# A change to a kernel

A Trainium2 kernel in Tile. Each change is traced through the code before it is run; then its result is given, and at the end why.

## The kernel

This version passes the check below.

~~~python
from contextlib import ExitStack
import numpy as np
import concourse.bass as bass
import concourse.tile as tile
from concourse import mybir
from concourse._compat import with_exitstack
from concourse.masks import make_identity
F32 = mybir.dt.float32
BF16 = mybir.dt.bfloat16
AF = mybir.ActivationFunctionType
ALU = mybir.AluOpType
AX = mybir.AxisListType
PSUM = bass.MemoryType.PSUM
DRAM = bass.MemoryType.DRAM
P = 128
C = 64
D8 = 8
HID = 128
R = 32
NBLK = P // R
NEG = -1.0e30
EPS = 1e-3
KWS = [0, 64] + list(range(1, 64))
NKW = len(KWS)
CH = 8
MLP_STEPS = 20
NORM_FROM = 20
def dft_tables():
    n = np.arange(P)
    kw = np.array(KWS)
    ang = 2.0 * np.pi * (np.outer(n, kw) % P) / P
    rw = np.stack([np.cos(ang), -np.sin(ang), -np.cos(ang)], axis=2).reshape(P, 3 * NKW)
    full = 2.0 * np.pi * (np.outer(n, n) % P) / P
    cos, sin = np.cos(full), np.sin(full)
    k = np.arange(64)
    back = 2.0 * np.pi * (np.outer(k, n) % P) / P
    re = 2.0 * np.cos(back) / P
    re[0] = 1.0 / P
    im = -2.0 * np.sin(back) / P
    im[0] = np.where(n % 2 == 0, 1.0, -1.0) / P
    idw = np.concatenate([re, im], axis=0)
    out = np.concatenate([rw, cos, sin, cos / P, sin / P, -sin / P, idw], axis=1)
    return np.ascontiguousarray(out.astype(np.float32))
TBL_W = 3 * NKW + 6 * P
def attention(tc, nc, x, w_q, b_q, w_k, b_k, w_v, b_v, gamma, x2):
    NB = x.shape[0]
    with ExitStack() as ctx:
        const = ctx.enter_context(tc.tile_pool(name="a_const", bufs=1))
        xpool = ctx.enter_context(tc.tile_pool(name="a_x", bufs=8))
        big = ctx.enter_context(tc.tile_pool(name="a_big", bufs=1))
        p2 = ctx.enter_context(tc.tile_pool(name="a_p2", bufs=2))
        p4 = ctx.enter_context(tc.tile_pool(name="a_p4", bufs=4))
        ps_e = ctx.enter_context(tc.tile_pool(name="a_pse", bufs=2, space=PSUM))
        ps_m = ctx.enter_context(tc.tile_pool(name="a_psm", bufs=4, space=PSUM))
        ident = const.tile([P, P], F32, tag="ident", name="ident")
        make_identity(nc, ident)
        identb = const.tile([P, P], BF16, tag="identb", name="identb")
        nc.vector.tensor_copy(identb, ident)
        negb = const.tile([P, P], BF16, tag="negb", name="negb")
        nc.vector.tensor_scalar_mul(negb, ident, NEG)
        wq = const.tile([P, 64], F32, tag="wq", name="wq")
        wk = const.tile([P, 64], F32, tag="wk", name="wk")
        bq = const.tile([P, 1], F32, tag="bq", name="bq")
        bk = const.tile([P, 1], F32, tag="bk", name="bk")
        wv = const.tile([P, 2, C + 1], F32, tag="wv", name="wv")
        bv = const.tile([P, 2, C + 1], F32, tag="bv", name="bv")
        gam = const.tile([P, 1], F32, tag="gam", name="gam")
        nc.gpsimd.memset(wq, 0.0)
        nc.gpsimd.memset(wk, 0.0)
        nc.gpsimd.memset(wv, 0.0)
        nc.gpsimd.memset(bv, 1.0)
        nc.gpsimd.memset(bq, 0.0)
        nc.gpsimd.memset(bk, 1.0)
        nc.sync.dma_start(out=gam, in_=gamma.unsqueeze(0).to_broadcast([P, 1]))
        for s in range(2):
            nc.sync.dma_start(out=wq[64 * s : 64 * s + 64, 32 * s : 32 * s + D8], in_=w_q)
            nc.sync.dma_start(out=wk[64 * s : 64 * s + 64, 32 * s : 32 * s + D8], in_=w_k)
            nc.sync.dma_start(out=wv[64 * s : 64 * s + 64, s, 0:C], in_=w_v)
            nc.sync.dma_start(out=bv[:, s, 0:C], in_=b_v.unsqueeze(0).to_broadcast([P, C]))
        for q in range(4):
            nc.sync.dma_start(out=bq[32 * q : 32 * q + D8, :], in_=b_q.unsqueeze(1))
            nc.sync.dma_start(out=bk[32 * q : 32 * q + D8, :], in_=b_k.unsqueeze(1))
        nc.vector.tensor_scalar_mul(wv, wv, gam)
        for s in range(2):
            nc.vector.tensor_scalar_mul(bv[:, s, 0:C], bv[:, s, 0:C], gam)
        wv2 = wv.rearrange("p s c -> p (s c)")
        bv2 = bv.rearrange("p s c -> p (s c)")
        def load(task):
            b, way, blk = task
            xb = xpool.tile([P, R, C], F32, tag="xb", name="xb")
            lo = blk * R
            if way == "H":
                nc.sync.dma_start(out=xb, in_=x[b, :, lo : lo + R, :])
            else:
                nc.sync.dma_start(out=xb, in_=x[b, lo : lo + R, :, :].rearrange("h w c -> w h c"))
            return xb
        class Block:
            pass
        def stage1(xb, mneg):
            s = Block()
            s.qt = p2.tile([P, 8, P], F32, tag="qt", name="qt")
            s.kt = p2.tile([P, 8, P], F32, tag="kt", name="kt")
            s.v = p2.tile([P, R, C + 1], F32, tag="v", name="v")
            xts = {}
            for ic in range(2):
                for g in range(2):
                    jc = 2 * g + ic
                    tp = ps_m.tile([P, 4, P], F32, tag="mm", name="tp")
                    for jj in range(4):
                        r = 2 * (4 * jc + jj)
                        nc.tensor.transpose(
                            tp[:, jj, :], xb[:, r : r + 2, :].rearrange("p s c -> p (s c)"), ident
                        )
                    xt = p4.tile([P, 4, P], F32, tag="xt", name="xt")
                    nc.vector.tensor_copy(xt, tp)
                    xts[g] = xt
                    yield s
                    vps = ps_e.tile([P, 2, 512], F32, tag="e", name="vps")
                    for jj in range(4):
                        o = (jj % 2) * 130
                        nc.tensor.matmul(
                            vps[:, jj // 2, o : o + 130], lhsT=xt[:, jj, :], rhs=wv2, start=True, stop=True
                        )
                    nc.vector.tensor_tensor(
                        s.v[:, 8 * jc : 8 * jc + 8, :].rearrange("p (a b s) c -> p a b (s c)", a=2, b=2),
                        vps[:, :, 0:260].rearrange("p a (b z) -> p a b z", b=2),
                        bv2.unsqueeze(1).unsqueeze(1).to_broadcast([P, 2, 2, 130]),
                        ALU.add,
                    )
                    yield s
                for w_, b_, t_ in ((wq, bq, s.qt), (wk, bk, s.kt)):
                    pq = ps_m.tile([P, 512], F32, tag="mm", name="pq")
                    for g in range(2):
                        nc.tensor.matmul(
                            pq[64 * g : 64 * g + 64, :],
                            lhsT=w_,
                            rhs=xts[g].rearrange("p j w -> p (j w)"),
                            start=True,
                            stop=True,
                        )
                    nc.scalar.activation(
                        t_[:, 4 * ic : 4 * ic + 4, :].rearrange("p i w -> p (i w)"), pq, AF.Identity, bias=b_
                    )
                yield s
            for q in range(4):
                e = ps_e.tile([P, 8, P], F32, tag="e", name="e1")
                rows = slice(32 * q, 32 * q + D8)
                for i in range(8):
                    nc.tensor.matmul(
                        e[:, i, :], lhsT=s.qt[rows, i, :], rhs=s.kt[rows, i, :], start=True, stop=True
                    )
                nc.vector.tensor_reduce(
                    mneg.rearrange("p (g i s) -> p g s i", g=2, s=2)[:, q // 2, q % 2, :],
                    e,
                    AX.X,
                    ALU.max,
                    negate=True,
                )
                yield s
            mt = ps_m.tile([R, P], F32, tag="mm", name="mt")
            nc.tensor.transpose(mt, mneg, ident)
            mts = p2.tile([R, P], F32, tag="mts", name="mts")
            nc.scalar.copy(mts, mt)
            for q in range(4):
                nc.scalar.dma_start(
                    out=s.qt[32 * q + D8 : 32 * q + D8 + 1, :, :],
                    in_=mts[16 * (q // 2) + q % 2 : 16 * (q // 2) + 16 : 2, :],
                )
            yield s
        def stage2(s, y, masked):
            yv = y.rearrange("p (g i s) c -> p g s i c", g=2, s=2)
            pend = []
            def values(q, att):
                for a in range(2):
                    yp = ps_m.tile([P, 4, C + 1], F32, tag="mm", name="yp")
                    for j in range(4):
                        i = 4 * a + j
                        r = 2 * (8 * (q // 2) + i) + q % 2
                        nc.tensor.matmul(yp[:, j, :], lhsT=att[:, i, :], rhs=s.v[:, r, :], start=True, stop=True)
                    nc.vector.tensor_copy(yv[:, q // 2, q % 2, 4 * a : 4 * a + 4, :], yp)
            for q in range(4):
                e = ps_e.tile([P, 8, P], F32, tag="e", name="e2")
                rows = slice(32 * q, 32 * q + D8 + 1)
                for a in range(2):
                    if masked:
                        nc.tensor.matmul(
                            e[:, 4 * a : 4 * a + 4, :],
                            lhsT=negb,
                            rhs=identb.unsqueeze(1).to_broadcast([P, 4, P]),
                            start=True,
                            stop=False,
                        )
                    for j in range(4):
                        i = 4 * a + j
                        nc.tensor.matmul(
                            e[:, i, :],
                            lhsT=s.kt[rows, i, :],
                            rhs=s.qt[rows, i, :],
                            start=not masked,
                            stop=j == 3 or not masked,
                        )
                att = p4.tile([P, 8, P], F32, tag="att", name="att", bufs=3)
                nc.scalar.activation(att, e, AF.Exp)
                if pend:
                    values(*pend.pop())
                pend.append((q, att))
                yield
            values(*pend.pop())
            yield
        tasks = [(b, way, blk) for b in range(NB) for way in "HW" for blk in range(NBLK)]
        loaded = {}
        state = {}
        img = {}
        def fetch(n):
            if n < len(tasks):
                loaded[n] = load(tasks[n])
        def begin(n):
            b, way, blk = tasks[n]
            if way == "H":
                if blk == 0:
                    o = img[b] = Block()
                    o.mh = p2.tile([P, P], F32, tag="mh", name="mh")
                    o.ah = p2.tile([P, P], F32, tag="ah", name="ah")
                    o.xs = []
                mneg = img[b].mh[:, blk * R : blk * R + R]
            else:
                mneg = p2.tile([P, R], F32, tag="mw", name="mw")
            xb = loaded.pop(n)
            for s in stage1(xb, mneg):
                state[n] = s
                s.mneg, s.xb = mneg, xb
                yield
        def end(n):
            b, way, blk = tasks[n]
            s = state.pop(n)
            o = img[b]
            if way == "H":
                if blk == 0:
                    o.yh = big.tile([P, P, C + 1], F32, tag="yh", name="yh")
                yield from stage2(s, o.yh[:, blk * R : blk * R + R, :], True)
                if blk == NBLK - 1:
                    o.mht = p2.tile([P, P], F32, tag="mht", name="mht")
                    o.dht = p2.tile([P, P], F32, tag="dht", name="dht")
                    for src, dst in ((o.mh, o.mht), (o.yh[:, :, C], o.dht)):
                        tp = ps_m.tile([P, P], F32, tag="mm", name="tpm")
                        nc.tensor.transpose(tp, src, ident)
                        nc.scalar.copy(dst, tp)
                yield
                return
            y = p2.tile([P, R, C + 1], F32, tag="yw", name="yw")
            yield from stage2(s, y, False)
            o.xs.append(s.xb)
            cols = slice(blk * R, blk * R + R)
            mh, mw, dh, dw = o.mht[:, cols], s.mneg, o.dht[:, cols], y[:, :, C]
            t = p2.tile([P, 5, R], F32, tag="tsm", name="tsm")
            nc.vector.tensor_tensor(t[:, 0, :], mh, mw, ALU.min)
            nc.vector.tensor_tensor(t[:, 1, :], t[:, 0, :], mh, ALU.subtract)
            nc.vector.tensor_tensor(t[:, 2, :], t[:, 0, :], mw, ALU.subtract)
            nc.scalar.activation(t[:, 1:3, :], t[:, 1:3, :], AF.Exp)
            nc.vector.tensor_tensor(t[:, 3, :], dh, t[:, 1, :], ALU.mult)
            nc.vector.tensor_tensor(t[:, 4, :], dw, t[:, 2, :], ALU.mult)
            nc.vector.tensor_tensor(t[:, 0, :], t[:, 3, :], t[:, 4, :], ALU.add)
            nc.vector.reciprocal(t[:, 0, :], t[:, 0, :])
            nc.vector.tensor_tensor(o.ah[:, cols], t[:, 1, :], t[:, 0, :], ALU.mult)
            nc.vector.tensor_tensor(t[:, 2, :], t[:, 2, :], t[:, 0, :], ALU.mult)
            nc.vector.tensor_tensor(
                y[:, :, 0:C], y[:, :, 0:C], t[:, 2, :].unsqueeze(2).to_broadcast([P, R, C]), ALU.mult
            )
            nc.gpsimd.tensor_tensor(s.xb, s.xb, y[:, :, 0:C], ALU.add)
            yield
            if blk == NBLK - 1:
                for c0 in range(0, C, 4):
                    tp = ps_m.tile([P, 4, P], F32, tag="mm", name="tpy")
                    for c in range(4):
                        nc.tensor.transpose(tp[:, c, :], o.yh[:, :, c0 + c], ident)
                    tm = p2.tile([P, 4, P], F32, tag="tm", name="tm")
                    nc.vector.tensor_tensor(
                        tm, tp, o.ah.unsqueeze(1).to_broadcast([P, 4, P]), ALU.mult
                    )
                    for k, xb in enumerate(o.xs):
                        xv = xb[:, :, c0 : c0 + 4].rearrange("p h c -> p c h")
                        nc.gpsimd.tensor_tensor(xv, xv, tm[:, :, k * R : k * R + R], ALU.add)
                    yield
                for k, xb in enumerate(o.xs):
                    nc.gpsimd.dma_start(out=x2[b][:, k * R : k * R + R, :], in_=xb)
                img.pop(b)
                yield
        for n in range(3):
            fetch(n)
        for _ in begin(0):
            pass
        for n in range(len(tasks)):
            fetch(n + 3)
            parts = [end(n)]
            if n + 1 < len(tasks):
                parts.insert(0, begin(n + 1))
            while parts:
                parts = [g for g in parts if next(g, StopIteration) is not StopIteration]
def mixer(tc, nc, x2, tbl, prm, out):
    NB = out.shape[0]
    (g1, b1, g2, b2, w_te, b_te, w_fc, b_fc, w_tp, b_tp, w_fe, b_fe, w_dw, b_dw, w_fp, b_fp) = prm
    HW = float(P * P)
    with ExitStack() as ctx:
        const = ctx.enter_context(tc.tile_pool(name="m_const", bufs=1))
        ps_f = ctx.enter_context(tc.tile_pool(name="m_psf", bufs=2, space=PSUM))
        ps_m = ctx.enter_context(tc.tile_pool(name="m_psm", bufs=4, space=PSUM))
        ident = const.tile([P, P], F32, tag="ident", name="m_ident")
        make_identity(nc, ident)
        tb = const.tile([P, TBL_W], F32, tag="tb", name="tb")
        nc.sync.dma_start(out=tb, in_=tbl)
        rw = tb[:, 0 : 3 * NKW]
        cos, sin, cosn, sinn, nsinn, idw = (
            tb[:, 3 * NKW + P * i : 3 * NKW + P * i + P] for i in range(6)
        )
        wplus = const.tile([P, 2 * HID], F32, tag="wplus", name="wplus")
        wminus = const.tile([P, 2 * HID], F32, tag="wminus", name="wminus")
        dc = const.tile([1, 2 * HID], F32, tag="dc", name="dc")
        bfc = const.tile([P, 2], F32, tag="bfc", name="bfc")
        wtp = const.tile([P, C], F32, tag="wtp", name="wtp")
        wtpn = const.tile([P, C], F32, tag="wtpn", name="wtpn")
        btp = const.tile([1, C], F32, tag="btp", name="btp")
        e0 = const.tile([1, P], F32, tag="e0", name="e0")
        wfe = const.tile([P, 2, HID], F32, tag="wfe", name="wfe")
        bfe = const.tile([P, 1], F32, tag="bfe", name="bfe")
        wdw = const.tile([P, 9], F32, tag="wdw", name="wdw")
        bdw = const.tile([P, 1], F32, tag="bdw", name="bdw")
        wfp = const.tile([P, C], F32, tag="wfp", name="wfp")
        bfp = const.tile([P, C], F32, tag="bfp", name="bfp")
        mhalf = const.tile([P, CH], F32, tag="mhalf", name="mhalf")
        nc.gpsimd.memset(mhalf, -0.5)
        with tc.tile_pool(name="m_prep", bufs=1) as prep:
            wte = prep.tile([C, HID], F32, tag="wte", name="wte")
            wfc = prep.tile([P, 2, 2 * HID], F32, tag="wfc", name="wfc")
            col = prep.tile([C, 4], F32, tag="col", name="col")
            bte = prep.tile([P, 1], F32, tag="bte", name="bte")
            bfe0 = prep.tile([P, 1], F32, tag="bfe0", name="bfe0")
            wfr = prep.tile([C, HID], F32, tag="wfr", name="wfr")
            nc.sync.dma_start(out=wte, in_=w_te)
            nc.sync.dma_start(out=wfc, in_=w_fc.rearrange("(s p) d -> p s d", p=P))
            for n, v in enumerate((g1, b1, g2, b2)):
                nc.sync.dma_start(out=col[:, n : n + 1], in_=v.unsqueeze(1))
            nc.sync.dma_start(out=bte, in_=b_te.unsqueeze(1))
            nc.sync.dma_start(out=bfe0, in_=b_fe.unsqueeze(1))
            nc.sync.dma_start(out=wfr, in_=w_fe)
            nc.sync.dma_start(out=bfc, in_=b_fc.rearrange("(s p) -> p s", p=P))
            nc.sync.dma_start(out=wtp, in_=w_tp)
            nc.sync.dma_start(out=btp, in_=b_tp.unsqueeze(0))
            nc.sync.dma_start(out=wdw, in_=w_dw.rearrange("a b o d -> d (a b o)"))
            nc.sync.dma_start(out=bdw, in_=b_dw.unsqueeze(1))
            nc.sync.dma_start(out=wfp, in_=w_fp)
            nc.sync.dma_start(out=bfp, in_=b_fp.unsqueeze(0).to_broadcast([P, C]))
            nc.gpsimd.memset(wfe, 0.0)
            for s in range(2):
                nc.sync.dma_start(out=wfe[64 * s : 64 * s + 64, s, :], in_=w_fe)
            g2c = prep.tile([P, 1], F32, tag="g2c", name="g2c")
            for s in range(2):
                nc.sync.dma_start(out=g2c[64 * s : 64 * s + 64, :], in_=g2.unsqueeze(1))
            nc.vector.tensor_scalar_mul(wfe, wfe, g2c)
            nc.gpsimd.memset(e0, 0.0)
            nc.gpsimd.memset(e0[:, 0:1], HW)
            nc.vector.tensor_scalar_mul(wtpn, wtp, -0.5)
            nc.vector.tensor_scalar_mul(wtp, wtp, 0.5)
            pv = ps_m.tile([P, 2], F32, tag="mm", name="pv")
            nc.tensor.matmul(pv[:, 0:1], lhsT=wte, rhs=col[:, 1:2], start=True, stop=True)
            nc.tensor.matmul(pv[:, 1:2], lhsT=wfr, rhs=col[:, 3:4], start=True, stop=True)
            u = prep.tile([P, 1], F32, tag="u", name="u")
            nc.vector.tensor_scalar(u, pv[:, 0:1], bte, HW, ALU.add, ALU.mult)
            nc.vector.tensor_scalar(bfe, pv[:, 1:2], bfe0, None, ALU.add)
            pd = ps_m.tile([1, 2 * HID], F32, tag="mm", name="pd")
            nc.tensor.matmul(pd, lhsT=u, rhs=wfc[:, 0, :], start=True, stop=True)
            nc.vector.tensor_copy(dc, pd)
            nc.vector.tensor_scalar_mul(wte, wte, col[:, 0:1])
            pt = ps_m.tile([P, C], F32, tag="mm", name="pt")
            nc.tensor.transpose(pt, wte, ident[0:C, 0:C])
            wtt = prep.tile([P, C], F32, tag="wtt", name="wtt")
            nc.vector.tensor_copy(wtt, pt)
            pw = ps_m.tile([P, 2 * HID], F32, tag="mm", name="pw")
            for s in range(2):
                nc.tensor.matmul(
                    pw[64 * s : 64 * s + 64, :], lhsT=wtt, rhs=wfc[:, s, :], start=True, stop=True
                )
            nc.vector.tensor_copy(wplus, pw)
            nc.vector.tensor_copy(wminus[0:64, :], pw[0:64, :])
            nc.vector.tensor_scalar_mul(wminus[64:128, :], pw[64:128, :], -1.0)
        xnp = ctx.enter_context(tc.tile_pool(name="m_xn", bufs=1))
        xp = ctx.enter_context(tc.tile_pool(name="m_x", bufs=2))
        big = ctx.enter_context(tc.tile_pool(name="m_big", bufs=1))
        p2 = ctx.enter_context(tc.tile_pool(name="m_p2", bufs=2))
        def norm(xo, xi, n):
            st = p2.tile([P, 3, CH], F32, tag="st", name="st", bufs=4)
            nc.vector.tensor_reduce(st[:, 0, 0:n], xi, AX.X, ALU.add)
            nc.vector.tensor_scalar_mul(st[:, 0, 0:n], st[:, 0, 0:n], 1.0 / C)
            nc.gpsimd.tensor_tensor(
                xo, xi, st[:, 0, 0:n].unsqueeze(2).to_broadcast([P, n, C]), ALU.subtract
            )
            sq = p2.tile([P, CH, C], F32, tag="sq", name="sq")
            nc.scalar.activation(sq[:, 0:n, :], xo, AF.Square)
            nc.vector.tensor_reduce(st[:, 1, 0:n], sq[:, 0:n, :], AX.X, ALU.add)
            nc.vector.tensor_scalar(st[:, 1, 0:n], st[:, 1, 0:n], 1.0 / C, EPS, ALU.mult, ALU.add)
            nc.gpsimd.tensor_tensor(st[:, 2, 0:n], st[:, 1, 0:n], mhalf[:, 0:n], ALU.pow)
            nc.gpsimd.tensor_tensor(
                xo, xo, st[:, 2, 0:n].unsqueeze(2).to_broadcast([P, n, C]), ALU.mult
            )
        images = {}
        def load_norm(b):
            xn = xnp.tile([P, P, C], F32, tag="xn", name="xn")
            nc.sync.dma_start(out=xn, in_=x2[b])
            images[b] = {"xn": xn}
            for h in range(0, P, CH):
                norm(xn[:, h : h + CH, :], xn[:, h : h + CH, :], CH)
                yield
        groups = [KWS[0:2]] + [KWS[k : k + 4] for k in range(2, NKW, 4)]
        halves = [groups[:9], groups[9:]]
        def fourier(b):
            im = images[b]
            xn = im["xn"]
            gt = big.tile([P, 2, 64, C], F32, tag="gt", name="gt")
            for half_groups in halves:
                place = {k: n for n, k in enumerate(k for g in half_groups for k in g)}
                nk = 3 * len(place)
                first = 3 * KWS.index(half_groups[0][0])
                at = big.tile([P, 34, 3, C], F32, tag="at", name="at")
                atv = at.rearrange("p k t c -> p (k t) c")
                for c0 in range(0, C, 4):
                    aps = ps_m.tile([P, 4, P], F32, tag="mm", name="aps")
                    for c in range(4):
                        nc.tensor.matmul(
                            aps[:, c, 0:nk], lhsT=xn[:, :, c0 + c], rhs=rw[:, first : first + nk],
                            start=True, stop=True,
                        )
                    dst = atv[:, 0:nk, c0 : c0 + 4].rearrange("p k c -> p c k")
                    if (c0 // 4) % 2:
                        nc.scalar.copy(dst, aps[:, :, 0:nk])
                    else:
                        nc.vector.tensor_copy(dst, aps[:, :, 0:nk])
                    if c0 % 16 == 12:
                        yield
                pend_fc, pend_tp = None, None
                for g in half_groups + [None, None]:
                    nxt = None
                    if g is not None:
                        fps = ps_m.tile([P, 4, P], F32, tag="mm", name="fps")
                        for n, k in enumerate(g):
                            a = at[:, place[k]]
                            nc.tensor.matmul(
                                fps[:, n, :], lhsT=a[:, 0:2, :].rearrange("p t c -> p (t c)"), rhs=cos,
                                start=True, stop=False,
                            )
                            nc.tensor.matmul(
                                fps[:, n, :], lhsT=a[:, 1:3, :].rearrange("p t c -> p (t c)"), rhs=sin,
                                start=False, stop=True,
                            )
                        f = p2.tile([P, 4, P], F32, tag="f", name="f")
                        nc.scalar.copy(f[:, 0 : len(g), :], fps[:, 0 : len(g), :])
                        nxt = (g, f)
                    tp_next = None
                    if pend_fc is not None:
                        gg, f = pend_fc
                        n = len(gg) * P
                        fv = f.rearrange("p k h -> p (k h)")[:, 0:n]
                        gs = []
                        for half in range(2):
                            ps = ps_f.tile([P, 2, 512], F32, tag="fc", name="fcps")
                            cols = slice(half * HID, half * HID + HID)
                            for sgn, w in enumerate((wplus, wminus)):
                                mean = gg[0] == 0
                                nc.tensor.matmul(
                                    ps[:, sgn, 0:n], lhsT=w[:, cols], rhs=fv, start=True, stop=not mean
                                )
                                if mean:
                                    nc.tensor.matmul(
                                        ps[:, sgn, 0:1], lhsT=dc[:, cols], rhs=ident[0:1, 0:1],
                                        start=False, stop=True,
                                    )
                            gl = p2.tile([P, 2, 512], F32, tag="gl%d" % half, name="gl")
                            nc.scalar.activation(
                                gl[:, :, 0:n], ps[:, :, 0:n], AF.Gelu, bias=bfc[:, half : half + 1]
                            )
                            nc.gpsimd.tensor_tensor(
                                gl[:, 0, 0:n], gl[:, 0, 0:n], gl[:, 1, 0:n],
                                ALU.add if half == 0 else ALU.subtract,
                            )
                            gs.append(gl)
                        tp_next = (gg, gs)
                    if pend_tp is not None:
                        gg, (gr, gi) = pend_tp
                        gps = ps_m.tile([P, 4, 2, C], F32, tag="mm", name="gps")
                        if gg[0] == 0:
                            nc.tensor.matmul(gps[:, 0, 0, :], lhsT=gr[:, 0, 0:P], rhs=wtp, start=True, stop=False)
                            nc.tensor.matmul(gps[:, 0, 0, :], lhsT=gi[:, 0, P : 2 * P], rhs=wtpn, start=False, stop=False)
                            nc.tensor.matmul(gps[:, 0, 0, :], lhsT=e0, rhs=btp, start=False, stop=True)
                            nc.tensor.matmul(gps[:, 0, 1, :], lhsT=gi[:, 0, 0:P], rhs=wtp, start=True, stop=False)
                            nc.tensor.matmul(gps[:, 0, 1, :], lhsT=gr[:, 0, P : 2 * P], rhs=wtp, start=False, stop=True)
                            k0, n = 0, 1
                        else:
                            k0, n = gg[0], len(gg)
                            for j in range(n):
                                for t, src in enumerate((gr, gi)):
                                    nc.tensor.matmul(
                                        gps[:, j, t, :], lhsT=src[:, 0, j * P : j * P + P], rhs=wtp,
                                        start=True, stop=True,
                                    )
                        nc.scalar.copy(
                            gt[:, :, k0 : k0 + n, :].rearrange("p t k c -> p k t c"), gps[:, 0:n, :, :]
                        )
                    pend_fc, pend_tp = nxt, tp_next
                    yield
            xs = im["x1"] = []
            for s in range(2):
                xt = xp.tile([P, 64, C], F32, tag="x1", name="x1")
                nc.sync.dma_start(out=xt, in_=x2[b][:, 64 * s : 64 * s + 64, :])
                xs.append(xt)
            for c0 in range(0, C, 4):
                yps = ps_m.tile([P, 4, P], F32, tag="mm", name="yps")
                for c in range(4):
                    gr, gi = gt[:, 0, :, c0 + c], gt[:, 1, :, c0 + c]
                    both = gt.rearrange("p t k c -> p (t k) c")[:, :, c0 + c]
                    nc.tensor.matmul(yps[:, c, :], lhsT=both, rhs=cosn, start=True, stop=False)
                    nc.tensor.matmul(yps[0:64, c, :], lhsT=gi, rhs=nsinn, start=False, stop=True)
                    nc.tensor.matmul(yps[64:128, c, :], lhsT=gr, rhs=sinn, start=False, stop=True)
                ys = p2.tile([P, 4, P], F32, tag="ys", name="ys")
                nc.scalar.copy(ys, yps)
                dps = ps_m.tile([P, 4, P], F32, tag="mm", name="dps")
                nc.tensor.matmul(
                    dps.rearrange("p c h -> p (c h)"), lhsT=idw, rhs=ys.rearrange("p c h -> p (c h)"),
                    start=True, stop=True,
                )
                for s in range(2):
                    xv = xs[s][:, :, c0 : c0 + 4].rearrange("p h c -> p c h")
                    nc.vector.tensor_tensor(xv, dps[:, :, 64 * s : 64 * s + 64], xv, ALU.add)
                yield
        def lines(xs, lo, hi):
            for s in range(2):
                a, z = max(lo, 64 * s), min(hi, 64 * s + 64)
                if a < z:
                    yield a - lo, xs[s][:, a - 64 * s : z - 64 * s, :]
        def mlp(b):
            xs = images.pop(b)["x1"]
            def expand(k, prev):
                xc = p2.tile([P, CH, C], F32, tag="xc", name="xc")
                (_, rows), = lines(xs, k * CH, k * CH + CH)
                norm(xc, rows, CH)
                tp = ps_m.tile([P, 4, P], F32, tag="mm", name="tpn")
                for j in range(4):
                    nc.tensor.transpose(
                        tp[:, j, :], xc[:, 2 * j : 2 * j + 2, :].rearrange("p s c -> p (s c)"), ident
                    )
                xt = p2.tile([P, 4, P], F32, tag="xtn", name="xtn")
                nc.scalar.copy(xt, tp)
                h2 = p2.tile([P, CH + 3, P + 2], F32, tag="h2", name="h2")
                nc.gpsimd.memset(h2[:, :, 0:1], 0.0)
                nc.gpsimd.memset(h2[:, :, P + 1 : P + 2], 0.0)
                if k == 0:
                    nc.gpsimd.memset(h2[:, 0:2, :], 0.0)
                else:
                    nc.scalar.copy(h2[:, 0:2, 1 : P + 1], prev[:, CH : CH + 2, 1 : P + 1])
                if k == P // CH - 1:
                    nc.gpsimd.memset(h2[:, CH + 2 : CH + 3, :], 0.0)
                for s in range(2):
                    hp = ps_m.tile([P, 4, P], F32, tag="mm", name="hp")
                    nc.tensor.matmul(
                        hp.rearrange("p j w -> p (j w)"), lhsT=wfe[:, s, :],
                        rhs=xt.rearrange("p j w -> p (j w)"), start=True, stop=True,
                    )
                    nc.scalar.activation(
                        h2[:, 2 : CH + 2, :].rearrange("p (j s) w -> p s j w", s=2)[:, s, :, 1 : P + 1],
                        hp, AF.Identity, bias=bfe,
                    )
                return h2
            def shrink(k, h2):
                last = k == P // CH - 1
                for i0, i1 in ([(1, CH)] if k == 0 else [(0, CH), (CH, CH + 1)] if last else [(0, CH)]):
                    n = i1 - i0
                    r0 = k * CH - 1 + i0
                    acc = p2.tile([P, CH, P], F32, tag="acc", name="acc")
                    av = acc[:, 0:n, :]
                    for t in range(9):
                        dy, dx = t // 3, t % 3
                        src = h2[:, i0 + dy : i1 + dy, dx : dx + P]
                        if t == 0:
                            nc.scalar.activation(av, src, AF.Identity, bias=bdw, scale=wdw[:, 0:1])
                        else:
                            nc.vector.scalar_tensor_tensor(
                                out=av, in0=src, scalar=wdw[:, t : t + 1], in1=av, op0=ALU.mult, op1=ALU.add
                            )
                    nc.scalar.activation(av, av, AF.Gelu)
                    op = ps_m.tile([P, CH, C], F32, tag="mm", name="op")
                    for i in range(n):
                        nc.tensor.matmul(op[:, i, :], lhsT=acc[:, i, :], rhs=wfp, start=True, stop=True)
                    ot = p2.tile([P, CH, C], F32, tag="ot", name="ot")
                    for o, rows in lines(xs, r0, r0 + n):
                        m = rows.shape[1]
                        nc.gpsimd.tensor_tensor(
                            ot[:, o : o + m, :], rows, bfp.unsqueeze(1).to_broadcast([P, m, C]), ALU.add
                        )
                    nc.vector.tensor_tensor(ot[:, 0:n, :], op[:, 0:n, :], ot[:, 0:n, :], ALU.add)
                    nc.sync.dma_start(
                        out=out[b, r0 : r0 + n, :, :].rearrange("h w c -> w h c"), in_=ot[:, 0:n, :]
                    )
            prev = expand(0, None)
            yield
            for k in range(P // CH):
                h2 = expand(k + 1, prev) if k + 1 < P // CH else None
                shrink(k, prev)
                prev = h2
                yield
        for _ in load_norm(0):
            pass
        for b in range(NB + 1):
            before = mlp(b - 1) if b > 0 else iter(())
            after = load_norm(b + 1) if b + 1 < NB else iter(())
            if b < NB:
                done = 0
                for i, _ in enumerate(fourier(b)):
                    if i * (P // CH + 1) >= done * MLP_STEPS:
                        next(before, None)
                        done += 1
                    if i >= NORM_FROM:
                        next(after, None)
            for rest in (before, after):
                for _ in rest:
                    pass
@with_exitstack
def attention_mixer_kernel(ctx: ExitStack, tc: tile.TileContext, x, w_q, b_q, w_k, b_k, w_v, b_v, gamma, *rest):
    nc = tc.nc
    *prm, tbl, out = rest
    NB = x.shape[0]
    dram = ctx.enter_context(tc.tile_pool(name="dram", bufs=1, space=DRAM))
    x2 = [dram.tile([P, P, C], F32, tag="x2_%d" % b, name="x2_%d" % b) for b in range(NB)]
    attention(tc, nc, x, w_q, b_q, w_k, b_k, w_v, b_v, gamma, x2)
    mixer(tc, nc, x2, tbl, prm, out)
_INS = [
    "x", "L0_conv_w_q", "L0_conv_b_q", "L0_conv_w_k", "L0_conv_b_k", "L0_conv_w_v", "L0_conv_b_v", "L0_conv_gamma",
    "L1_conv_g1", "L1_conv_b1", "L1_conv_g2", "L1_conv_b2", "L1_conv_w_te", "L1_conv_b_te", "L1_conv_w_fc",
    "L1_conv_b_fc", "L1_conv_w_tp", "L1_conv_b_tp", "L1_conv_w_fe", "L1_conv_b_fe", "L1_conv_w_dw", "L1_conv_b_dw",
    "L1_conv_w_fp", "L1_conv_b_fp",
]
def build(inputs):
    import concourse.bacc as bacc
    nc = bacc.Bacc("TRN2", target_bir_lowering=False, num_devices=1)
    arrays, args = {}, []
    named = [(n, inputs[n]) for n in _INS] + [("dft", dft_tables())]
    for name, a in named:
        a = np.ascontiguousarray(a)
        arrays[f"in_{name}_dram"] = a
        args.append(nc.dram_tensor(f"in_{name}_dram", a.shape, mybir.dt.from_np(a.dtype), kind="ExternalInput").ap())
    args.append(nc.dram_tensor("out_0_dram", inputs["x"].shape, F32, kind="ExternalOutput").ap())
    with tile.TileContext(nc) as tc:
        attention_mixer_kernel(tc, *args)
    return nc, arrays
def kernel(**inputs):
    from concourse.bass_utils import run_bass_kernel_spmd
    nc, arrays = build(inputs)
    r = run_bass_kernel_spmd(nc, [arrays], core_ids=[0])
    return r.results[0]["out_0_dram"]
~~~

## The check

Each version is built for the chip and then run in the instruction-level simulator with its race detector on. The run must end, and the outputs must be finite and agree with the reference within bounds. A version can fail by a data race, a semaphore race, a deadlock, NaN or inf, wrong values, a read of memory that it has not written, or a refusal by the build. The simulator fills memory that was never written with NaN and refuses most reads of bytes that still belong to an earlier tile. Tile gives a tile its slot at its first write; tiles of one tag take their slots in the order in which the code first writes them, while other ready work may be reordered; a deadlock over slots is found when the kernel is built.

## Change 1, to the kernel above

~~~diff
--- before.py
+++ after.py
@@ -23,7 +23,7 @@
 KWS = [0, 64] + list(range(1, 64))
 NKW = len(KWS)
 CH = 8
-MLP_STEPS = 20
+MLP_STEPS = 36
 NORM_FROM = 20
 def dft_tables():
     n = np.arange(P)
~~~

### Trace

1. One hunk. `MLP_STEPS = 20` becomes `MLP_STEPS = 36`. It is read only in `if i * (P // CH + 1) >= done * MLP_STEPS`, which decides when `next(before, None)` runs `mlp(b - 1)` inside `fourier(b)`. No shape or index changes. What moves is the code order of first writes in shared tags: PSUM `mm` (4 slots), `st`, `sq`, `ot`.

2. Trips of `fourier`. `groups` has 1 + 16 = 17 entries, since `range(2, 65, 4)` gives 16; `halves` are 9 and 8. First half: 4 yields from `c0 % 16 == 12`, then 9 + 2, so i = 0..14. Second half: 4 + 10, so i = 15..28. The `x1` tiles are made and loaded at i = 29, together with the c0 = 0 pass; the 16 back passes run for i = 29..44.

3. Trips of `mlp`. Call 0 is `expand(0)`; call j (1..16) is `expand(j)` for j below 16, then `shrink(j-1)`. There are 17 useful calls. With 20, call 16 needs 17i >= 320, so i = 19: all old `x1` reads come before i = 29. With 36: call 0 at i = 0, call 1 at i = 3 (51 >= 36), call 13 at i = 28 (476 >= 468), call 14 at i = 30 (510 >= 504; 493 falls short), call 15 at i = 32 (544 >= 540), call 16 at i = 34 (578 >= 576). Three calls now come after the new `x1` loads.

4. Does that overwrite live rows? `xp` has `bufs=2` and one tag. At i = 29 `expand(13)` and `shrink(12)` are written. Old `xs[0]` holds lines 0..63; its last reader is `shrink(8)`, starting at line 63, so its slot can be freed. Old `xs[1]` is still read by `expand(14)`, `expand(15)` and `shrink(13..15)`. Tile holds the second new `x1` load until that tile is released, so no overwrite occurs. The question becomes whether the remaining readers can run.

5. What waits on that load: at i = 29 `nc.vector.tensor_tensor(xv, dps[:, :, 64 * s : 64 * s + 64], xv, ALU.add)` with s = 1 reads new `xs[1]`. Until it runs, that `dps` keeps its `mm` slot. `yps` is released by `nc.scalar.copy(ys, yps)`, independent of `x1`; `ys` is released by the `dps` matmul.

6. The `mm` order by hand, each trip writing fourier first and mlp second. i = 29: `yps`, `dps` #0 (held). i = 30: `yps`, `dps` #1 (held), then call 14: `tpn`, two `hp`, `op` of `shrink(13)`, which can cycle through the two free slots. i = 31: `yps`, `dps` #2 (held), one slot free. i = 32: `yps` through the last slot, then `dps` #3 (held). All four slots are now held. Next in code order is call 15: `tpn` of `expand(15)`, a fifth tile with no slot.

7. Can reordering escape? First writes within `mm` follow code order, so `tpn` of call 15 cannot precede `dps` #3, and the `op` of `shrink(14)` comes later still. Could old `xs[1]` be released without those? `shrink(15)` reads it through `ot`, in two rounds, the second for line 127. `ot` has two slots; three `ot` tiles follow `shrink(13)`: one for 14 and two for 15. The third needs the first released, which needs `nc.vector.tensor_tensor(ot[:, 0:n, :], op[:, 0:n, :], ...)` of `shrink(14)`, hence an `mm` slot. So old `xs[1]` stays live.

8. The cycle: `op` of `shrink(14)` and `tpn` wait for an `mm` slot; the `mm` slots wait for the s = 1 adds on `dps` #0..#3; those wait for the load of new `xs[1]`; that load waits for the last read of old `xs[1]`, which waits for `op`. Freeing slot 0 for new `xs[0]` does not help, since each `dps` needs both adds.

9. Does it need several images? With `NB` = 1, `before` is empty during `fourier(0)` and the pacing is inert. The value of `x.shape[0]` is not printed; the pipelining with `load_norm(b + 1)` only has a use for `NB` of 2 or more. `load_norm` in `after` uses no `mm` tile and breaks no link.

10. Weighing: no race and no stale read, because slot release protects the old rows. For `NB` above 1 the slot cycle exists on every schedule that keeps tag order, and it would be found at build. The forecast is a deadlock over slots.

Verdict before the run: it deadlocks (chance of passing: 6 in 100).

### Result

The version deadlocked.

~~~text
DeadlockException: Deadlock detected!
Tile x1_19060 (needed by I-19061, InstDMACopy from kernel.py::511) is waiting for a slot of tag 'x1' (without tag= or offset=, a tile's tag is its name) of pool 'm_x' (bufs=2); all of that tag's slots are held by x1_17137, x1_19058.
Tile xn_20601 (needed by I-20602, InstDMACopy from kernel.py::407) is waiting for a slot of tag 'xn' (without tag= or offset=, a tile's tag is its name) of pool 'm_xn' (bufs=1); all of that tag's slots are held by xn_18532.
Tile ot_19368 (needed by I-19369, InstTensorTensor from kernel.py::593) is waiting for a slot of tag 'ot' (without tag= or offset=, a tile's tag is its name) of pool 'm_p2' (bufs=2); all of that tag's slots are held by ot_19269, ot_19351.
Tile tpn_19231 (needed by I-19232, InstMatmult from kernel.py::545) is waiting for a slot of tag 'mm' of pool 'm_psm' (bufs=4); all of that tag's slots are held by dps_19077, dps_19106, dps_19187, dps_19216.
Tile h2_19726 (needed by I-19727, InstMemset from kernel.py::551) is waiting for a slot of tag 'h2' (without tag= or offset=, a tile's tag is its name) of pool 'm_p2' (bufs=2); all of that tag's slots are held by h2_19238, h2_19626.
If the tiles on a line above must be live at the same time, raise bufs= for their tag or give some of them another tag.
  line 653, in kernel: nc, arrays = build(inputs)
  line 648, in build: with tile.TileContext(nc) as tc:
~~~

## Trying a fix

Steps 4 to 8 found this fault: x1_19060 is the second new half, refused while x1_17137 (old) and x1_19058 hold `bufs=2`; dps_19077 to dps_19216 are the four stuck tiles, tpn_19231 the fifth. Quarter tiles with five slots let the old lines 96..127 outlive the load.

~~~diff
--- before.py
+++ after.py
@@ -384,5 +384,5 @@
             nc.vector.tensor_scalar_mul(wminus[64:128, :], pw[64:128, :], -1.0)
         xnp = ctx.enter_context(tc.tile_pool(name="m_xn", bufs=1))
-        xp = ctx.enter_context(tc.tile_pool(name="m_x", bufs=2))
+        xp = ctx.enter_context(tc.tile_pool(name="m_x", bufs=5))
         big = ctx.enter_context(tc.tile_pool(name="m_big", bufs=1))
         p2 = ctx.enter_context(tc.tile_pool(name="m_p2", bufs=2))
@@ -507,7 +507,7 @@
                     yield
             xs = im["x1"] = []
-            for s in range(2):
-                xt = xp.tile([P, 64, C], F32, tag="x1", name="x1")
-                nc.sync.dma_start(out=xt, in_=x2[b][:, 64 * s : 64 * s + 64, :])
+            for s in range(4):
+                xt = xp.tile([P, 32, C], F32, tag="x1", name="x1")
+                nc.sync.dma_start(out=xt, in_=x2[b][:, 32 * s : 32 * s + 32, :])
                 xs.append(xt)
             for c0 in range(0, C, 4):
@@ -526,13 +526,13 @@
                     start=True, stop=True,
                 )
-                for s in range(2):
+                for s in range(4):
                     xv = xs[s][:, :, c0 : c0 + 4].rearrange("p h c -> p c h")
-                    nc.vector.tensor_tensor(xv, dps[:, :, 64 * s : 64 * s + 64], xv, ALU.add)
+                    nc.vector.tensor_tensor(xv, dps[:, :, 32 * s : 32 * s + 32], xv, ALU.add)
                 yield
         def lines(xs, lo, hi):
-            for s in range(2):
-                a, z = max(lo, 64 * s), min(hi, 64 * s + 64)
+            for s in range(4):
+                a, z = max(lo, 32 * s), min(hi, 32 * s + 32)
                 if a < z:
-                    yield a - lo, xs[s][:, a - 64 * s : z - 64 * s, :]
+                    yield a - lo, xs[s][:, a - 32 * s : z - 32 * s, :]
         def mlp(b):
             xs = images.pop(b)["x1"]
~~~

At i = 29 `shrink(12)`, the last reader of old lines 64..95, is already written, so only one old quarter waits on later calls; four new quarters fit beside it. Each tile takes 8 KiB per partition, so five take 40 KiB against 32 before. The mixer total comes to about 199 KiB, below the roughly 208 usable. Blocks of eight starting on multiples of eight stay inside one quarter in `expand`; `shrink` already handles a split. A miscounted space total is the main risk. Chance of passing: 92 in 100.

The patched version passed the check.

The run confirms that five quarter slots end the cycle with `MLP_STEPS = 36` kept; the patched version was not run on a chip. It cures the fault without extra order, and the later `mlp` calls stay. It gives up 8 KiB per partition and the two-part loads and adds, now four each. The pass shows that the tiles fit, not the total of 199 KiB. No other place needs mending.

## Why change 1 failed

The deciding rule, stated with the check, is that tiles of one tag are first written in code order. A new tile must therefore not wait for a release that depends on a later tile of another tag, when every slot of that tag is held by tiles that the new tile's own readers must first release.

In the kernel before the change, 20 protected these lines: call 16 fell at i = 19, so every read of the old `x1` rows was written before the new tiles at i = 29.

On a chip. The build stops while the instructions are being ordered, so no program exists and nothing reaches a chip.

The trace in hindsight. The forecast was right; steps 6 to 8 decided it. The ids agree with the order counted in step 6: they advance by 29 between the first two holders of `mm` and between the last two, but by 81 between the middle two, where call 14 stands, and the waiting `tpn` follows the fourth.

Step 9 had no printed value of `NB` to rest on. The result settles it above 1, since the old `x1` holder belongs to an earlier image. Step 7's claim that the `ot` chain keeps old `xs[1]` live is borne out by the `ot` line: its third tile after `shrink(13)` is the one that waits.

Step 1 counts `ot` among the tags whose order moves, but only `shrink` writes that tag, so the order within it does not move.

To carry over. When a pacing constant interleaves two generators that share slot tags, count the trip at which the older one's last read of a tile is written against the trip at which the newer one first writes that tag. If it comes later, check whether that read needs, directly or through the release of other tiles, a slot of another tag all of whose slots the newer one can hold until its own new tile arrives.
